# A change to a kernel

A Trainium2 kernel in raw Bass. Each change is traced through the code before it is run; then its result is given, and at the end why.

## The inputs

From the reference program:

~~~python
kernel_name = 'mk_dlrm_tower_d1_rec_r8_e8b203'
~~~

The reference program's inputs, by name, type and shape:

~~~text
dense_ctx: float32 [512, 16]
ids: int32 [512, 48]
tbl_0: float32 [1250, 32]
tbl_1: float32 [125000, 32]
tbl_2: float32 [125000, 32]
tbl_3: float32 [1000, 32]
tbl_4: float32 [125000, 32]
tbl_5: float32 [1000, 32]
tbl_6: float32 [12500, 32]
tbl_7: float32 [1000, 32]
tbl_8: float32 [1250, 32]
tbl_9: float32 [12500, 32]
tbl_10: float32 [1250, 32]
tbl_11: float32 [125000, 32]
tbl_12: float32 [1250, 32]
tbl_13: float32 [1000, 32]
tbl_14: float32 [12500, 32]
tbl_15: float32 [1000, 32]
tbl_16: float32 [1250, 32]
tbl_17: float32 [1000, 32]
tbl_18: float32 [1250, 32]
tbl_19: float32 [1250, 32]
tbl_20: float32 [1250, 32]
tbl_21: float32 [1000, 32]
tbl_22: float32 [12500, 32]
tbl_23: float32 [125000, 32]
tbl_24: float32 [1000, 32]
tbl_25: float32 [12500, 32]
tbl_26: float32 [1000, 32]
tbl_27: float32 [125000, 32]
tbl_28: float32 [1000, 32]
tbl_29: float32 [1000, 32]
tbl_30: float32 [1250, 32]
tbl_31: float32 [12500, 32]
tbl_32: float32 [12500, 32]
tbl_33: float32 [12500, 32]
tbl_34: float32 [1250, 32]
tbl_35: float32 [12500, 32]
tbl_36: float32 [12500, 32]
tbl_37: float32 [1000, 32]
tbl_38: float32 [1250, 32]
tbl_39: float32 [12500, 32]
tbl_40: float32 [1250, 32]
tbl_41: float32 [1250, 32]
tbl_42: float32 [1250, 32]
tbl_43: float32 [1000, 32]
tbl_44: float32 [1250, 32]
tbl_45: float32 [12500, 32]
tbl_46: float32 [12500, 32]
tbl_47: float32 [1250, 32]
W_top1: float32 [208, 512]
b_top1: float32 [512]
W_top2: float32 [512, 256]
b_top2: float32 [256]
W_top3: float32 [256, 1]
L0_rec_W0: float32 [2304, 128]
L0_rec_b0: float32 [128]
L0_rec_W1: float32 [3072, 128]
L0_rec_b1: float32 [128]
~~~

## The kernel

This version passes the check below.

~~~python
import numpy as np
from contextlib import ExitStack
import concourse.bass as bass
from concourse import mybir
F32 = mybir.dt.float32
F32R = mybir.dt.float32r
I32 = mybir.dt.int32
ALU = mybir.AluOpType
ACT = mybir.ActivationFunctionType
AX = mybir.AxisListType
B, F, K, C = 512, 48, 32, 128
HID = C // 2
DENSE = 16
N1, N2 = 512, 256
P = 128
NBLK = B // P
KT = 4
COLS = KT * P
TILES = B * K // COLS
U, V = 8, 16
NA = F // U
NBX, NBY = F // V, HID // V
MIX = NA
SHIFTS = U // 2 + 1
RIGHT = [("x", 1), ("x", 2), ("x", 0), ("x", "mix"), ("y", 0), ("y", 1), ("y", 2), ("y", 3)]
NG, NGX, NGY = len(RIGHT), NBX + 1, NBY
BANKS = 4
assert NGX % BANKS == 0 and NGY % BANKS == 0
PAIRS0 = [((0, 0), (0, 1)), ((0, 1), (2, 3)), ((1, 1), (0, 1)), ((1, 1), (2, 4)), ((2, 3), (0, MIX))]
PAIRS1 = [((NGX + b, NGX + b), (2 * i, 2 * i + 1)) for b in range(NBY) for i in range(NA // 2)]
PAIRS = PAIRS0 + PAIRS1
NP0, NP1, NP = len(PAIRS0), len(PAIRS1), len(PAIRS)
FIRST = [min(j for j in range(NP) if g in PAIRS[j][0]) for g in range(NG)]
LAST = [max(j for j in range(NP) if g in PAIRS[j][0]) for g in range(NG)]
KIND = "PDPNPDPNPDPNPDPNP"
assert len(KIND) == NP
SPLIT = [j for j in range(NP) if KIND[j] != "N"]
NATIVE = [j for j in range(NP) if KIND[j] == "N"]
RING = 6
SLOT = [j % RING for j in range(NP0)] + [j % RING for j in range(NP1)]
assert NP0 <= RING and NP1 % RING == 0
GATHERS_PER_STEP = 7
LOOP_FROM = 5
assert LOOP_FROM % 2 == 1 and TILES % 2 == 0
PE_TRANSPOSE = 3
PE_LEFT = {MIX: 9, 0: 10, 1: 11, 2: 13, 3: 13, 4: 15, 5: 15}
PE_RIGHT = [13, 14, 16, 16, 1, 4, 7, 10]
ACT_ROWS = 0
ACT_HIGH_X = 6
ACT_LEFT = {MIX: 10, 0: 14, 1: 14, 2: 16, 3: 16, 4: NP, 5: NP}
ACT_RELU0 = 8
ACT_RELU1 = 3
DVE_LOW_Y = 9
DVE_LOW_X = 7
DVE_SUM1 = 5
DVE_SUM0 = 1
DVE_LATE = 1
LEFT_ORDER = [MIX, 0, 1, 2, 3, 4, 5]
PICK_RIGHT = {0: NA + 1, 1: NA + 2, 2: NA + 3, 3: NA + 4, "mix": NA + 5}
NPICK = NA + 6
def pair_index(s, j):
    if isinstance(s, int):
        if s == 0:
            return j
        if s == TILES:
            return NP * s - NP1 + j - NP0
    return s * NP + (j - NP1)
def count(kinds, s, j):
    n0 = sum(1 for x in range(NP0) if KIND[x] in kinds)
    n1 = sum(1 for x in range(NP0, NP) if KIND[x] in kinds)
    here = sum(1 for x in range(j + 1) if KIND[x] in kinds)
    if isinstance(s, int):
        if s == 0:
            return here
        if s == TILES:
            here -= n0
    return s * (n0 + n1) + (here - n1)
def group_index(s, g):
    if isinstance(s, int):
        if s == 0:
            return g
        if s == TILES:
            return NG * s - NGY + g - NGX
    return s * NG + (g - NGY)
def before(s, j, here):
    at = s if isinstance(s, int) else LOOP_FROM
    x, y = at, j
    while x >= 0:
        y -= 1
        if y < 0:
            x, y = x - 1, NP - 1
        if x >= 0 and present(x, y) and here(y):
            return pair_index(s, j) - (pair_index(at, j) - pair_index(x, y) - 1)
    return None
def present(s, j):
    if isinstance(s, int):
        return 0 <= s <= TILES and not (s == 0 and j >= NP0) and not (s == TILES and j < NP0)
    return True
def steps(engine, step):
    for s in range(-1, LOOP_FROM):
        step(s, s // 2, s % 2)
    with engine.Fori(0, (TILES - 1 - LOOP_FROM) // 2) as i:
        step(i * 2 + LOOP_FROM, i + LOOP_FROM // 2, 1)
        step(i * 2 + LOOP_FROM + 1, i + LOOP_FROM // 2 + 1, 0)
    for s in (TILES - 1, TILES):
        step(s, s // 2, s % 2)
def has(s, lo, hi):
    return not isinstance(s, int) or lo <= s <= hi
def build(nc, ids, dense, tables, w0, b0, w1, b1, wt1, bt1, wt2, bt2, wt3, pick_c, mix_rows_c, factors_c, out):
    with ExitStack() as ctx:
        def sb(name, shape, dt):
            return ctx.enter_context(nc.sbuf_tensor(name, shape, dt))
        def pb(name, shape, dt):
            return ctx.enter_context(nc.psum_tensor(name, shape, dt))
        def sem(name):
            return ctx.enter_context(nc.semaphore(name))
        mix_rows = sb("mix_rows", [P, 2], I32)
        factors = sb("factors", [P, 2], F32)
        idx = sb("idx", [P, NBLK, F], I32)
        rows = sb("rows", [P, F, NBLK * K], F32)
        rows_t = sb("rows_t", [P, KT, P], F32)
        ident = sb("ident", [P, P], F32)
        pick = sb("pick", [P, NPICK, P], F32R)
        xs = sb("xs", [P, COLS], F32R)
        left = sb("left", [P, 2 * NA + 1, COLS], F32)
        y = sb("y", [P, 2, COLS], F32)
        ys = sb("ys", [P, 2, COLS], F32R)
        z = sb("z", [P, 2, COLS], F32)
        prod = sb("prod", [P, RING, 2, COLS], F32)
        prod_hi = sb("prod_hi", [P, RING, 2, COLS], F32R)
        prod_lo = sb("prod_lo", [P, RING, 2, COLS], F32R)
        w_full = sb("w_full", [P, max(1, len(NATIVE)), 2, C], F32)
        w_hi = sb("w_hi", [P, len(SPLIT), 2, C], F32R)
        w_lo = sb("w_lo", [P, len(SPLIT), 2, C], F32R)
        sums0 = sb("sums0", [P, TILES // 2, P], F32)
        sums1 = sb("sums1", [P, TILES // 2, P], F32)
        bias0 = sb("bias0", [P, 1], F32)
        bias1 = sb("bias1", [P, 1], F32)
        top1 = sb("top1", [P, 2, N1], F32)
        top2 = sb("top2", [P, N1 // P, N2], F32)
        top3 = sb("top3", [P, N2 // P], F32)
        tbias1 = sb("tbias1", [P, N1 // P], F32)
        tbias2 = sb("tbias2", [P, N2 // P], F32)
        dense_in = sb("dense_in", [P, NBLK, DENSE], F32)
        h_in = sb("h_in", [P, 2, B], F32)
        h1 = left[:, 0:N1 // P, :]
        h2 = left[:, NA:NA + N2 // P, :]
        y_out = z[0:1, 0, :]
        pick_f = sums1[:, 0:NPICK, :]
        w0_fg = prod[:, 0:3].rearrange("p r e c -> p (r e c)")[:, 0:NA * NBX * C] \
            .rearrange("p (a b c) -> p a b c", a=NA, b=NBX)
        w0_gf = prod[:, 3:6].rearrange("p r e c -> p (r e c)")[:, 0:NA * NBX * C] \
            .rearrange("p (a b c) -> p a b c", a=NA, b=NBX)
        w1_fh = left[:, 0:NA].rearrange("p a c -> p (a c)").rearrange("p (a b c) -> p a b c", a=NA, b=NBY)
        w0_mix = left[:, NA, 0:2 * C].rearrange("p (o c) -> p o c", o=2)
        def weight(j):
            found = []
            for g, a in zip(*PAIRS[j]):
                of, b = RIGHT[g]
                found.append(w0_mix[:, 0, :] if a == MIX else (w0_fg if of == "x" else w1_fh)[:, a, b, :])
            return found
        acc0 = pb("acc0", [P, COLS], F32)
        acc1 = pb("acc1", [P, COLS], F32)
        right = pb("right", [P, BANKS, COLS], F32)
        stage = pb("stage", [P, 2, COLS], F32)
        ids_in = sem("ids_in")
        gathered = [sem(f"gathered{m}") for m in range(NBLK)]
        w_in = sem("w_in")
        mix_in = sem("mix_in")
        mix_w_in = sem("mix_w_in")
        factors_in = sem("factors_in")
        pick_in = sem("pick_in")
        small_in = sem("small_in")
        dense_inn = sem("dense_inn")
        consts = sem("consts")
        picks = sem("picks")
        pad0 = sem("pad0")
        w_sum = sem("w_sum")
        w_his = sem("w_his")
        w_los = sem("w_los")
        dense_t = sem("dense_t")
        dense_c = sem("dense_c")
        zeroed = sem("zeroed")
        tile_in = sem("tile_in")
        rows_t_ready = sem("rows_t_ready")
        transposed = sem("transposed")
        x_hi = sem("x_hi")
        x_lo = sem("x_lo")
        left_made = sem("left_made")
        left_ready = sem("left_ready")
        right_ready = sem("right_ready")
        multiplied = sem("multiplied")
        hi_ready = sem("hi_ready")
        lo_by_dve = sem("lo_by_dve")
        lo_by_pool = sem("lo_by_pool")
        contracted = sem("contracted")
        y_ready = sem("y_ready")
        y_hi = sem("y_hi")
        y_lo = sem("y_lo")
        z_ready = sem("z_ready")
        summed0 = sem("summed0")
        summed1 = sem("summed1")
        h_ready = sem("h_ready")
        top_mm = sem("top_mm")
        top_act = sem("top_act")
        stored = sem("stored")
        block = ctx.enter_context(nc.Block())
        W_DMAS = U * (2 * NBX + NBY)
        def load_weight(engine, dst, src, u, b):
            engine.dma_start(dst[V * u:V * (u + 1), :, b, :], src[u, b]).then_inc(w_in, 16)
        @block.sync
        def _(sp):
            sp.dma_start(idx[:], ids.rearrange("(m p) f -> p m f", p=P)).then_inc(ids_in, 16)
            sp.dma_start(mix_rows[:], mix_rows_c).then_inc(mix_in, 16)
            sp.dma_start(factors[:], factors_c).then_inc(factors_in, 16)
            sp.dma_start(pick_f, pick_c).then_inc(pick_in, 16)
            for u in range(U):
                for b in range(NBX):
                    load_weight(sp, w0_fg, w0.rearrange("(a u b v) c -> u b v a c", a=NA, u=U, b=NBX), u, b)
                    load_weight(sp, w0_gf, w0.rearrange("(b v a u) c -> u b v a c", b=NBX, v=V, a=NA), u, b)
            sp.dma_start(bias0[:], b0.rearrange("(p o) -> p o", o=1)).then_inc(small_in, 16)
            sp.dma_start(bias1[:], b1.rearrange("(p o) -> p o", o=1)).then_inc(small_in, 16)
            sp.dma_start(tbias1[:], bt1.rearrange("(p n) -> p n", p=P)).then_inc(small_in, 16)
            sp.dma_start(tbias2[:], bt2.rearrange("(p n) -> p n", p=P)).then_inc(small_in, 16)
            sp.dma_start(top3[:], wt3.rearrange("(p n) o -> p (n o)", p=P)).then_inc(small_in, 16)
            sp.dma_start(top2[:], wt2.rearrange("(p n) c -> p n c", p=P)).then_inc(small_in, 16)
            sp.dma_start(top1[:, 1, :], wt1[HID:HID + P, :]).then_inc(small_in, 16)
            sp.dma_start(dense_in[:], dense.rearrange("(m p) d -> p m d", p=P)).then_inc(dense_inn, 16)
            sp.wait_ge(zeroed, 1)
            sp.dma_start(top1[HID:P, 0, :], wt1[0:HID, :]).then_inc(small_in, 16)
            sp.dma_start(top1[0:DENSE, 0, :], wt1[HID + P:HID + P + DENSE, :]).then_inc(small_in, 16)
            sp.wait_ge(top_act, 3)
            sp.dma_start(out.rearrange("b o -> o b"), y_out).then_inc(stored, 16)
            sp.wait_ge(stored, 16)
        @block.gpsimd
        def _(pool):
            def gather(m, f):
                nc.gpsimd.indirect_dma_start(
                    rows[:, f, m * K:(m + 1) * K], None, tables[f],
                    bass.IndirectOffsetOnAxis(ap=idx[:, m, f:f + 1], axis=0)).then_inc(gathered[m], 16)
            pool.wait_ge(ids_in, 16)
            nc.gpsimd.memset(ident[:], 0.0).then_inc(consts, 1)
            pool.wait_ge(consts, 1)
            nc.gpsimd.affine_select(out=ident[:], in_=ident[:], compare_op=ALU.not_equal, fill=1.0, base=0,
                                    pattern=[[-1, P]], channel_multiplier=1).then_inc(consts, 1)
            pool.wait_ge(mix_in, 16)
            for f in range(F):
                gather(0, f)
                if f in (8, 9):
                    nc.gpsimd.indirect_dma_start(
                        w0_mix[:, f - 8, :], None, w0,
                        bass.IndirectOffsetOnAxis(ap=mix_rows[:, f - 8:f - 7], axis=0)).then_inc(mix_w_in, 16)
            def step(s, gathers=()):
                pairs = [j for j in range(NP) if KIND[j] == "P" and present(s, j)]
                gathers = list(gathers)
                for j in pairs:
                    for m, f in gathers[:1]:
                        gather(m, f)
                    gathers = gathers[1:]
                    pool.wait_ge(hi_ready, count("DP", s, j))
                    nc.gpsimd.tensor_tensor(prod_lo[:, SLOT[j]], prod[:, SLOT[j]],
                                            prod_hi[:, SLOT[j]].bitcast(F32), ALU.subtract) \
                        .then_inc(lo_by_pool, 1)
                for m, f in gathers:
                    gather(m, f)
            def admit():
                pool.sem_inc(tile_in, 1)
            pool.wait_ge(gathered[0], 16 * F)
            for t in range(P // (KT * NBLK)):
                admit()
            tiles_per_block = TILES // NBLK
            queue = [(m, f) for m in range(1, NBLK) for f in range(F)]
            last_gather_step = (NBLK - 1) * tiles_per_block
            for s in range(last_gather_step):
                m = s // tiles_per_block + 1
                mine = [q for q in queue if q[0] == m][:GATHERS_PER_STEP]
                queue = [q for q in queue if q not in mine]
                step(s, mine)
                if s % tiles_per_block == tiles_per_block - 2:
                    pool.wait_ge(gathered[m], 16 * F)
                    for t in range(tiles_per_block):
                        admit()
            assert not queue
            with pool.Fori(last_gather_step, TILES) as s:
                step(s)
            step(TILES)
        @block.tensor
        def _(pe):
            pe.wait_ge(consts, 2)
            pe.wait_ge(dense_inn, 16)
            for m in range(NBLK):
                last = nc.tensor.transpose(acc0[0:DENSE, m * P:(m + 1) * P], dense_in[:, m, :], ident[:])
            last.then_inc(dense_t, 1)
            pe.wait_ge(picks, 1)
            pe.wait_ge(w_his, 1)
            pe.wait_ge(w_los, 1)
            pe.wait_ge(dense_c, 1)
            def transpose(t):
                pe.wait_ge(rows_t_ready, t + 1)
                if has(t, 1, TILES):
                    pe.wait_ge(left_ready, t * (NA + 1) - 1)
                for k in range(KT):
                    last = nc.tensor.transpose(stage[:, 0, k * P:(k + 1) * P], rows_t[:, k, :], ident[:])
                last.then_inc(transposed, 1)
            def make_left(t, a):
                n = LEFT_ORDER.index(a)
                if n == 0:
                    pe.wait_ge(x_hi, t + 1)
                    pe.wait_ge(x_lo, t + 1)
                if n >= 2:
                    pe.wait_ge(left_ready, t * (NA + 1) + n - 1)
                elif n == 0 and has(t, 1, TILES):
                    pe.wait_ge(left_ready, t * (NA + 1))
                nc.tensor.matmul(stage[:, (1 + n) % 2, :], pick[:, a, :], xs[:], start=True, stop=True) \
                    .then_inc(left_made, 1)
            def make_right(s, par, g):
                done = before(s, FIRST[g], lambda j: any(x != g and (x - g) % BANKS == 0 for x in PAIRS[j][0]))
                if done is not None:
                    pe.wait_ge(multiplied, done)
                if g == NGX:
                    pe.wait_ge(y_hi, s)
                    pe.wait_ge(y_lo, s)
                src = xs[:] if g < NGX else ys[:, (par + 1) % 2, :]
                nc.tensor.matmul(right[:, g % BANKS, :], pick[:, PICK_RIGHT[RIGHT[g][1]], :], src,
                                 start=True, stop=True).then_inc(right_ready, 1)
            def contract(s, j):
                layer = int(j >= NP0)
                acc = (acc0, acc1)[layer][:]
                first, final = (j == 0, j == NP0 - 1) if layer == 0 else (j == NP0, j == NP - 1)
                if j == 0 and has(s, 1, TILES):
                    pe.wait_ge(y_ready, s)
                    pe.wait_ge(y_hi, s)
                if j == NP0 and has(s, 2, TILES):
                    pe.wait_ge(z_ready, s - 1)
                slot = SLOT[j]
                if KIND[j] == "N":
                    pe.wait_ge(multiplied, pair_index(s, j) + 1)
                    n = NATIVE.index(j)
                    for e in range(2):
                        last = nc.tensor.matmul(acc, w_full[:, n, e, :], prod[:, slot, e, :],
                                                start=(first and e == 0), stop=(final and e == 1))
                else:
                    n = SPLIT.index(j)
                    pe.wait_ge(hi_ready, count("DP", s, j))
                    for e in range(2):
                        nc.tensor.matmul(acc, w_hi[:, n, e, :], prod_hi[:, slot, e, :],
                                         start=(first and e == 0), stop=False)
                        nc.tensor.matmul(acc, w_lo[:, n, e, :], prod_hi[:, slot, e, :], start=False, stop=False)
                    if KIND[j] == "D":
                        pe.wait_ge(lo_by_dve, count("D", s, j))
                    else:
                        pe.wait_ge(lo_by_pool, count("P", s, j))
                    for e in range(2):
                        last = nc.tensor.matmul(acc, w_hi[:, n, e, :], prod_lo[:, slot, e, :],
                                                start=False, stop=(final and e == 1))
                last.then_inc(contracted, 1)
            def step(s, half, par):
                for j in range(NP):
                    for ahead in (0, 1):
                        t = s + ahead
                        if not has(t, 0, TILES - 1):
                            continue
                        here = j + NP * (1 - ahead)
                        if PE_TRANSPOSE == here:
                            transpose(t)
                        for a in LEFT_ORDER:
                            if PE_LEFT[a] == here:
                                make_left(t, a)
                        for g in range(NGX):
                            if PE_RIGHT[g] == here:
                                make_right(t, (par + ahead) % 2, g)
                    for g in range(NGX, NG):
                        if PE_RIGHT[g] == j and has(s, 1, TILES):
                            make_right(s, par, g)
                    if present(s, j):
                        contract(s, j)
            steps(pe, step)
            pe.wait_ge(small_in, 16 * 9)
            pe.wait_ge(h_ready, 3)
            banks = [acc0[:], acc1[:], stage[:, 0, :], stage[:, 1, :]]
            for n in range(N1 // P):
                for c in range(2):
                    last = nc.tensor.matmul(banks[n], top1[:, c, :].rearrange("p (m n) -> p n m", m=P)[:, n, :],
                                            h_in[:, c, :], start=(c == 0), stop=(c == 1))
            last.then_inc(top_mm, 1)
            pe.wait_ge(top_act, 1)
            for n in range(N2 // P):
                for c in range(N1 // P):
                    last = nc.tensor.matmul(right[:, n, :],
                                            top2[:, c, :].rearrange("p (m n) -> p n m", m=P)[:, n, :],
                                            h1[:, c, :], start=(c == 0), stop=(c == N1 // P - 1))
            last.then_inc(top_mm, 1)
            pe.wait_ge(top_act, 2)
            for c in range(N2 // P):
                last = nc.tensor.matmul(right[0:1, 2, :], top3[:, c:c + 1], h2[:, c, :],
                                        start=(c == 0), stop=(c == N2 // P - 1))
            last.then_inc(top_mm, 1)
        @block.vector
        def _(dve):
            nc.vector.memset(rows_t[:], 0.0).then_inc(pad0, 1)
            nc.vector.memset(top1[:, 0, :], 0.0)
            nc.vector.memset(h_in[:, 0, :], 0.0).then_inc(zeroed, 1)
            dve.wait_ge(pick_in, 16)
            nc.vector.tensor_copy(pick[:], pick_f).then_inc(picks, 1)
            dve.wait_ge(zeroed, 1)
            dve.wait_ge(dense_t, 1)
            nc.vector.tensor_copy(h_in[0:DENSE, 0, :], acc0[0:DENSE, :]).then_inc(dense_c, 1)
            dve.wait_ge(w_in, 16 * W_DMAS)
            for b in range(NBX):
                nc.vector.tensor_tensor(w0_fg[:, 0:2 * b + 1, b, :], w0_fg[:, 0:2 * b + 1, b, :],
                                        w0_gf[:, 0:2 * b + 1, b, :], ALU.add).then_inc(w_sum, 1)
            dve.wait_ge(mix_w_in, 32)
            nc.vector.tensor_tensor(w0_mix[:, 0, :], w0_mix[:, 0, :], w0_mix[:, 1, :], ALU.add).then_inc(w_sum, 1)
            dve.wait_ge(factors_in, 16)
            dve.wait_ge(w_sum, NBX + 1)
            for b in range(NBX):
                nc.vector.tensor_scalar(w0_fg[:, 2 * b, b, :], w0_fg[:, 2 * b, b, :], factors[:, 0:1], None,
                                        ALU.mult).then_inc(w_sum, 1)
            nc.vector.tensor_scalar(w0_mix[:, 0, :], w0_mix[:, 0, :], factors[:, 1:2], None, ALU.mult) \
                .then_inc(w_sum, 1)
            dve.wait_ge(w_his, 1)
            for n, j in enumerate(SPLIT):
                for e, w in enumerate(weight(j)):
                    last = nc.vector.tensor_tensor(w_lo[:, n, e, :], w, w_hi[:, n, e, :].bitcast(F32),
                                                   ALU.subtract)
            last.then_inc(w_los, 1)
            def low_x(t):
                dve.wait_ge(x_hi, t + 1)
                nc.vector.tensor_tensor(xs[HID:P, :], stage[0:HID, 0, :], xs[0:HID, :].bitcast(F32),
                                        ALU.subtract).then_inc(x_lo, 1)
            def low_y(s, par):
                dve.wait_ge(y_hi, s + 1)
                dve.wait_ge(y_ready, s + 1)
                nc.vector.tensor_tensor(ys[HID:P, par, :], y[0:HID, par, :], ys[0:HID, par, :].bitcast(F32),
                                        ALU.subtract).then_inc(y_lo, 1)
            def multiply(s, par, j):
                g, a = PAIRS[j]
                if j in FIRST:
                    dve.wait_ge(right_ready, group_index(s, max(g)) + 1)
                if j < NP0:
                    dve.wait_ge(left_ready, s * (NA + 1) + max(LEFT_ORDER.index(x) for x in a) + 1)
                free = before(s, j, lambda x: SLOT[x] == SLOT[j])
                if free is not None:
                    dve.wait_ge(contracted, free)
                t_par = par if j < NP0 else 1 - par
                at = [2 * NA if x == MIX else t_par * NA + x for x in a]
                x = g[0] % BANKS
                if g[0] == g[1]:
                    r = right[:, x, :].unsqueeze(1).broadcast_to([P, 2, COLS])
                else:
                    r = right[:, x:x + 2, :]
                nc.vector.tensor_tensor(prod[:, SLOT[j]], r, left[:, at[0]:at[1] + 1:at[1] - at[0], :],
                                        ALU.mult).then_inc(multiplied, 1)
            def low(s, j):
                dve.wait_ge(hi_ready, count("DP", s, j))
                nc.vector.tensor_tensor(prod_lo[:, SLOT[j]], prod[:, SLOT[j]],
                                        prod_hi[:, SLOT[j]].bitcast(F32), ALU.subtract).then_inc(lo_by_dve, 1)
            def sum_over_k(src, dst):
                return nc.vector.tensor_reduce(dst, src.rearrange("p t (k b) -> p b (t k)", k=KT), AX.X, ALU.add)
            def sum0(s, half):
                dve.wait_ge(y_ready, s)
                sum_over_k(y[HID:P], sums0[HID:P, bass.ds(half - 1, 1), :].rearrange("p o b -> p (o b)")) \
                    .then_inc(summed0, 1)
            def sum1(s, half):
                dve.wait_ge(z_ready, s - 1)
                sum_over_k(z[:], sums1[:, bass.ds(half - 1, 1), :].rearrange("p o b -> p (o b)")) \
                    .then_inc(summed1, 1)
            def step(s, half, par):
                late = []
                for j in range(NP):
                    if present(s, j):
                        multiply(s, par, j)
                    while late and (late[0] <= j - DVE_LATE or not present(s, j)):
                        low(s, late.pop(0))
                    if present(s, j) and KIND[j] == "D":
                        late.append(j)
                    if j == DVE_SUM0 and par == 0 and has(s, 2, TILES):
                        sum0(s, half)
                    if j == DVE_SUM1 and par == 1 and has(s, 3, TILES):
                        sum1(s, half)
                    if j == DVE_LOW_Y and has(s, 0, TILES - 1):
                        low_y(s, par)
                    if j == DVE_LOW_X and has(s, -1, TILES - 2):
                        low_x(s + 1)
                while late:
                    low(s, late.pop(0))
            steps(dve, step)
            per = TILES // 2 // NBLK
            dve.wait_ge(summed0, TILES // 2)
            dve.wait_ge(dense_c, 1)
            nc.vector.tensor_reduce(h_in[HID:P, 0, :].rearrange("p (m b) -> p m b", m=NBLK),
                                    sums0[HID:P].rearrange("p (m t) b -> p m b t", t=per),
                                    AX.X, ALU.add).then_inc(h_ready, 1)
            sum1(TILES + 1, TILES // 2)
            dve.wait_ge(summed1, TILES // 2)
            nc.vector.tensor_reduce(h_in[:, 1, :].rearrange("p (m b) -> p m b", m=NBLK),
                                    sums1[:].rearrange("p (m t) b -> p m b t", t=per),
                                    AX.X, ALU.add).then_inc(h_ready, 2)
        @block.scalar
        def _(act):
            for u in range(U):
                for b in range(NBY):
                    load_weight(act, w1_fh, w1.rearrange("(a u b v) c -> u b v a c", a=NA, u=U, b=NBY), u, b)
            act.wait_ge(w_sum, 2 * (NBX + 1))
            for j in range(NP):
                for e, w in enumerate(weight(j)):
                    if j in NATIVE:
                        last = nc.scalar.copy(w_full[:, NATIVE.index(j), e, :], w)
                    else:
                        last = nc.scalar.copy(w_hi[:, SPLIT.index(j), e, :], w)
            last.then_inc(w_his, 1)
            act.wait_ge(pad0, 1)
            act.wait_ge(small_in, 16 * 9)
            act.wait_ge(w_los, 1)
            def take_rows(t):
                act.wait_ge(tile_in, t + 1)
                if has(t, 1, TILES):
                    act.wait_ge(transposed, t)
                nc.scalar.copy(rows_t[:, :, 0:F],
                               rows[:, :, bass.ds(t * KT, KT)].rearrange("p f k -> p k f")) \
                    .then_inc(rows_t_ready, 1)
            def high_x(t):
                act.wait_ge(transposed, t + 1)
                if has(t, 1, TILES):
                    act.wait_ge(right_ready, group_index(t - 1, NGX - 1) + 1)
                nc.scalar.copy(xs[0:HID, :], stage[0:HID, 0, :]).then_inc(x_hi, 1)
            def store_left(t, par, a):
                n = LEFT_ORDER.index(a)
                act.wait_ge(left_made, t * (NA + 1) + n + 1)
                if a == MIX:
                    if has(t, 1, TILES):
                        act.wait_ge(multiplied, pair_index(t - 1, NP0 - 1) + 1)
                elif has(t, 2, TILES):
                    act.wait_ge(multiplied, pair_index(t - 1, NP - NA // 2 + a // 2) + 1)
                at = 2 * NA if a == MIX else par * NA + a
                nc.scalar.copy(left[:, at, :], stage[:, (1 + n) % 2, :]).then_inc(left_ready, 1)
            def high(s, j):
                act.wait_ge(multiplied, pair_index(s, j) + 1)
                nc.scalar.copy(prod_hi[:, SLOT[j]], prod[:, SLOT[j]]).then_inc(hi_ready, 1)
            def relu0(s, half, par):
                act.wait_ge(contracted, pair_index(s, NP0 - 1) + 1)
                if has(s, 2, TILES):
                    act.wait_ge(summed0, half)
                    act.wait_ge(right_ready, group_index(s - 1, NG - 1) + 1)
                    act.wait_ge(y_lo, s - 1)
                nc.scalar.activation(ys[0:HID, par, :], acc0[0:HID, :], ACT.Relu, bias=bias0[0:HID]) \
                    .then_inc(y_hi, 1)
                nc.scalar.activation(y[:, par, :], acc0[:], ACT.Relu, bias=bias0[:]).then_inc(y_ready, 1)
            def relu1(s, half, par):
                act.wait_ge(contracted, pair_index(s - 1, NP - 1) + 1)
                if has(s, 4, TILES + 1):
                    act.wait_ge(summed1, half - 1)
                nc.scalar.activation(z[:, par, :], acc1[:], ACT.Relu, bias=bias1[:]).then_inc(z_ready, 1)
            def step(s, half, par):
                for j in range(NP):
                    if KIND[j] != "N" and present(s, j):
                        high(s, j)
                    if j == ACT_RELU1 and has(s, 2, TILES):
                        relu1(s, half, par)
                    if j == ACT_RELU0 and has(s, 0, TILES - 1):
                        relu0(s, half, par)
                    for ahead in (0, 1):
                        t = s + ahead
                        if not has(t, 0, TILES - 1):
                            continue
                        here = j + NP * (1 - ahead)
                        if ACT_ROWS == here:
                            take_rows(t)
                        if ACT_HIGH_X == here:
                            high_x(t)
                        for a in LEFT_ORDER:
                            if ACT_LEFT[a] == here:
                                store_left(t, (par + ahead) % 2, a)
            steps(act, step)
            relu1(TILES + 1, (TILES + 1) // 2, (TILES + 1) % 2)
            banks = [acc0[:], acc1[:], stage[:, 0, :], stage[:, 1, :]]
            act.wait_ge(top_mm, 1)
            for n in range(N1 // P):
                last = nc.scalar.activation(h1[:, n, :], banks[n], ACT.Relu, bias=tbias1[:, n:n + 1])
            last.then_inc(top_act, 1)
            act.wait_ge(top_mm, 2)
            for n in range(N2 // P):
                last = nc.scalar.activation(h2[:, n, :], right[:, n, :], ACT.Relu, bias=tbias2[:, n:n + 1])
            last.then_inc(top_act, 1)
            act.wait_ge(top_mm, 3)
            nc.scalar.copy(y_out, right[0:1, 2, :]).then_inc(top_act, 1)
def constants():
    picks = np.zeros((P, NPICK, P), np.float32)
    mix_rows = np.zeros((P, 2), np.int32)
    factors = np.ones((P, 2), np.float32)
    def set_pick(n, p, feature):
        picks[feature, n, p] = picks[HID + feature, n, p] = 1.0
    for p in range(P):
        for a in range(NA):
            set_pick(a, p, U * a + p // V)
        for b in range(NBY):
            set_pick(PICK_RIGHT[b], p, V * b + p % V)
        d, i, block = p // (U * NBX), p // NBX % U, p % NBX
        if d < SHIFTS:
            f, g = V * block + U + i, V * block + U + (i + d) % U
            set_pick(MIX, p, f)
            set_pick(PICK_RIGHT["mix"], p, g)
            mix_rows[p] = f * F + g, g * F + f
            factors[p, 1] = 0.5 if d in (0, U // 2) else 1.0
        factors[p, 0] = 0.5 if p % V < U else 1.0
    return picks, mix_rows, factors
def kernel(**inputs):
    import concourse.bacc as bacc
    from concourse.bass_utils import run_bass_kernel_spmd
    nc = bacc.Bacc("TRN2", target_bir_lowering=False, num_devices=1)
    arrays = {}
    def put(name, a=None):
        a = np.ascontiguousarray(inputs[name] if a is None else a)
        arrays["in_" + name] = a
        return nc.dram_tensor("in_" + name, a.shape, mybir.dt.from_np(a.dtype), kind="ExternalInput").ap()
    out = nc.dram_tensor("out_y", (B, 1), F32, kind="ExternalOutput").ap()
    tables = [put(f"tbl_{f}") for f in range(F)]
    picks, mix_rows, factors = constants()
    build(nc, put("ids"), put("dense_ctx"), tables, put("L0_rec_W0"), put("L0_rec_b0"), put("L0_rec_W1"),
          put("L0_rec_b1"), put("W_top1"), put("b_top1"), put("W_top2"), put("b_top2"), put("W_top3"),
          put("picks", picks), put("mix_rows", mix_rows), put("factors", factors), out)
    r = run_bass_kernel_spmd(nc, [arrays], core_ids=[0])
    return r.results[0]["out_y"]
~~~

## The check

Each version is built for the chip and then run in the instruction-level simulator with its race detector on. The run must end, and the outputs must be finite and agree with the reference within bounds. A version can fail by a data race, a semaphore race, a deadlock, NaN or inf, wrong values, a read of memory that it has not written, or a refusal by the build. The simulator fills memory that was never written with NaN and refuses most reads of bytes that still belong to an earlier tile. The race detector takes semaphore waits and drains, with what follows from them, as order. Queue order serves between TensorE's matmuls and transposes, except in the row-tile case below; on another engine it does not order a compute instruction's write after an earlier compute instruction's read, whatever the distance. It also counts as data races, when nothing orders them, two engines on one PSUM bank and 32-partition quadrant, reads included; two matmuls from different row tiles of one tiling mode into one bank and quadrant; and two Pool instructions in which different Q7 cores both read or both write the same 16 partitions, the cores being counted from each operand's start partition. A wait on an engine's compute instruction covers its earlier compute instructions. Most reads of SBUF or PSUM bytes last written under another tensor's name are refused, padding included.

## Change 1, to the kernel above

~~~diff
--- before.py
+++ after.py
@@ -40,14 +40,18 @@
 SLOT = [j % RING for j in range(NP0)] + [j % RING for j in range(NP1)]
 assert NP0 <= RING and NP1 % RING == 0
 GATHERS_PER_STEP = 7
+ROW_BLOCKS = 2
+TPB = TILES // NBLK
+LEFTS = 3
+SP_LOOP_FROM = 3
 LOOP_FROM = 5
 assert LOOP_FROM % 2 == 1 and TILES % 2 == 0
 PE_TRANSPOSE = 3
-PE_LEFT = {MIX: 9, 0: 10, 1: 11, 2: 13, 3: 13, 4: 15, 5: 15}
+PE_MIX = 9
 PE_RIGHT = [13, 14, 16, 16, 1, 4, 7, 10]
 ACT_ROWS = 0
 ACT_HIGH_X = 6
-ACT_LEFT = {MIX: 10, 0: 14, 1: 14, 2: 16, 3: 16, 4: NP, 5: NP}
+ACT_MIX = 10
 ACT_RELU0 = 8
 ACT_RELU1 = 3
 DVE_LOW_Y = 9
@@ -55,9 +59,9 @@
 DVE_SUM1 = 5
 DVE_SUM0 = 1
 DVE_LATE = 1
-LEFT_ORDER = [MIX, 0, 1, 2, 3, 4, 5]
-PICK_RIGHT = {0: NA + 1, 1: NA + 2, 2: NA + 3, 3: NA + 4, "mix": NA + 5}
-NPICK = NA + 6
+PICK_RIGHT = {0: 0, 1: 1, 2: 2, 3: 3, "mix": 4}
+PICK_MIX = 5
+NPICK = 6
 def pair_index(s, j):
     if isinstance(s, int):
         if s == 0:
@@ -106,6 +110,8 @@
         step(s, s // 2, s % 2)
 def has(s, lo, hi):
     return not isinstance(s, int) or lo <= s <= hi
+def at_tile(dram, t):
+    return dram[bass.ds(t, 1)].rearrange("o r c -> (o r) c")
 def build(nc, ids, dense, tables, w0, b0, w1, b1, wt1, bt1, wt2, bt2, wt3, pick_c, mix_rows_c, factors_c, out):
     with ExitStack() as ctx:
         def sb(name, shape, dt):
@@ -117,12 +123,14 @@
         mix_rows = sb("mix_rows", [P, 2], I32)
         factors = sb("factors", [P, 2], F32)
         idx = sb("idx", [P, NBLK, F], I32)
-        rows = sb("rows", [P, F, NBLK * K], F32)
+        rows = sb("rows", [P, F, ROW_BLOCKS * K], F32)
         rows_t = sb("rows_t", [P, KT, P], F32)
         ident = sb("ident", [P, P], F32)
         pick = sb("pick", [P, NPICK, P], F32R)
         xs = sb("xs", [P, COLS], F32R)
-        left = sb("left", [P, 2 * NA + 1, COLS], F32)
+        x_full = sb("x_full", [HID, COLS], F32)
+        left = sb("left", [P, LEFTS * NA, COLS], F32)
+        left_mix = sb("left_mix", [P, COLS], F32)
         y = sb("y", [P, 2, COLS], F32)
         ys = sb("ys", [P, 2, COLS], F32R)
         z = sb("z", [P, 2, COLS], F32)
@@ -165,6 +173,9 @@
         stage = pb("stage", [P, 2, COLS], F32)
         ids_in = sem("ids_in")
         gathered = [sem(f"gathered{m}") for m in range(NBLK)]
+        x_stored = sem("x_stored")
+        x_saved = sem("x_saved")
+        left_in = sem("left_in")
         w_in = sem("w_in")
         mix_in = sem("mix_in")
         mix_w_in = sem("mix_w_in")
@@ -186,8 +197,8 @@
         transposed = sem("transposed")
         x_hi = sem("x_hi")
         x_lo = sem("x_lo")
-        left_made = sem("left_made")
-        left_ready = sem("left_ready")
+        mix_made = sem("mix_made")
+        mix_ready = sem("mix_ready")
         right_ready = sem("right_ready")
         multiplied = sem("multiplied")
         hi_ready = sem("hi_ready")
@@ -205,9 +216,10 @@
         top_act = sem("top_act")
         stored = sem("stored")
         block = ctx.enter_context(nc.Block())
+        x_dram = nc.dram_tensor("x_dram", (TILES, F, COLS), F32, kind="Internal").ap()
         W_DMAS = U * (2 * NBX + NBY)
         def load_weight(engine, dst, src, u, b):
-            engine.dma_start(dst[V * u:V * (u + 1), :, b, :], src[u, b]).then_inc(w_in, 16)
+            engine.dma_start(dst[u:P:U, :, b, :], src[u, b]).then_inc(w_in, 16)
         @block.sync
         def _(sp):
             sp.dma_start(idx[:], ids.rearrange("(m p) f -> p m f", p=P)).then_inc(ids_in, 16)
@@ -229,6 +241,24 @@
             sp.wait_ge(zeroed, 1)
             sp.dma_start(top1[HID:P, 0, :], wt1[0:HID, :]).then_inc(small_in, 16)
             sp.dma_start(top1[0:DENSE, 0, :], wt1[HID + P:HID + P + DENSE, :]).then_inc(small_in, 16)
+            def save(t):
+                sp.wait_ge(x_stored, t + 1)
+                sp.dma_start(at_tile(x_dram, t), x_full[0:F, :]).then_inc(x_saved, 16)
+            def copy_left(t):
+                sp.wait_ge(x_saved, 16 * t + 16)
+                if has(t, 1, TILES):
+                    sp.wait_ge(left_in, 16 * V * t)
+                if has(t, LEFTS, TILES):
+                    sp.wait_ge(multiplied, pair_index(t - LEFTS + 1, NP - 1) + 1)
+                for v in range(V):
+                    sp.dma_start(left[U * v:U * (v + 1), bass.ds(t % LEFTS * NA, NA), :],
+                                 at_tile(x_dram, t).rearrange("(a u) c -> u a c", u=U)).then_inc(left_in, 16)
+            for t in range(SP_LOOP_FROM):
+                save(t)
+                copy_left(t)
+            with sp.Fori(SP_LOOP_FROM, TILES) as t:
+                save(t)
+                copy_left(t)
             sp.wait_ge(top_act, 3)
             sp.dma_start(out.rearrange("b o -> o b"), y_out).then_inc(stored, 16)
             sp.wait_ge(stored, 16)
@@ -236,7 +266,7 @@
         def _(pool):
             def gather(m, f):
                 nc.gpsimd.indirect_dma_start(
-                    rows[:, f, m * K:(m + 1) * K], None, tables[f],
+                    rows[:, f, m % ROW_BLOCKS * K:(m % ROW_BLOCKS + 1) * K], None, tables[f],
                     bass.IndirectOffsetOnAxis(ap=idx[:, m, f:f + 1], axis=0)).then_inc(gathered[m], 16)
             pool.wait_ge(ids_in, 16)
             nc.gpsimd.memset(ident[:], 0.0).then_inc(consts, 1)
@@ -266,19 +296,20 @@
             def admit():
                 pool.sem_inc(tile_in, 1)
             pool.wait_ge(gathered[0], 16 * F)
-            for t in range(P // (KT * NBLK)):
+            for t in range(TPB):
                 admit()
-            tiles_per_block = TILES // NBLK
             queue = [(m, f) for m in range(1, NBLK) for f in range(F)]
-            last_gather_step = (NBLK - 1) * tiles_per_block
+            last_gather_step = (NBLK - 1) * TPB
             for s in range(last_gather_step):
-                m = s // tiles_per_block + 1
+                m = s // TPB + 1
                 mine = [q for q in queue if q[0] == m][:GATHERS_PER_STEP]
                 queue = [q for q in queue if q not in mine]
+                if mine and mine[0][1] == 0 and m >= ROW_BLOCKS:
+                    pool.wait_ge(rows_t_ready, (m - ROW_BLOCKS + 1) * TPB)
                 step(s, mine)
-                if s % tiles_per_block == tiles_per_block - 2:
+                if s % TPB == TPB - 2:
                     pool.wait_ge(gathered[m], 16 * F)
-                    for t in range(tiles_per_block):
+                    for t in range(TPB):
                         admit()
             assert not queue
             with pool.Fori(last_gather_step, TILES) as s:
@@ -298,21 +329,19 @@
             def transpose(t):
                 pe.wait_ge(rows_t_ready, t + 1)
                 if has(t, 1, TILES):
-                    pe.wait_ge(left_ready, t * (NA + 1) - 1)
+                    pe.wait_ge(x_stored, t)
+                    pe.wait_ge(x_hi, t)
+                    pe.wait_ge(x_lo, t)
                 for k in range(KT):
                     last = nc.tensor.transpose(stage[:, 0, k * P:(k + 1) * P], rows_t[:, k, :], ident[:])
                 last.then_inc(transposed, 1)
-            def make_left(t, a):
-                n = LEFT_ORDER.index(a)
-                if n == 0:
-                    pe.wait_ge(x_hi, t + 1)
-                    pe.wait_ge(x_lo, t + 1)
-                if n >= 2:
-                    pe.wait_ge(left_ready, t * (NA + 1) + n - 1)
-                elif n == 0 and has(t, 1, TILES):
-                    pe.wait_ge(left_ready, t * (NA + 1))
-                nc.tensor.matmul(stage[:, (1 + n) % 2, :], pick[:, a, :], xs[:], start=True, stop=True) \
-                    .then_inc(left_made, 1)
+            def make_mix(t):
+                pe.wait_ge(x_hi, t + 1)
+                pe.wait_ge(x_lo, t + 1)
+                if has(t, 1, TILES):
+                    pe.wait_ge(mix_ready, t)
+                nc.tensor.matmul(stage[:, 1, :], pick[:, PICK_MIX, :], xs[:], start=True, stop=True) \
+                    .then_inc(mix_made, 1)
             def make_right(s, par, g):
                 done = before(s, FIRST[g], lambda j: any(x != g and (x - g) % BANKS == 0 for x in PAIRS[j][0]))
                 if done is not None:
@@ -363,9 +392,8 @@
                         here = j + NP * (1 - ahead)
                         if PE_TRANSPOSE == here:
                             transpose(t)
-                        for a in LEFT_ORDER:
-                            if PE_LEFT[a] == here:
-                                make_left(t, a)
+                        if PE_MIX == here:
+                            make_mix(t)
                         for g in range(NGX):
                             if PE_RIGHT[g] == here:
                                 make_right(t, (par + ahead) % 2, g)
@@ -433,24 +461,33 @@
                 dve.wait_ge(y_ready, s + 1)
                 nc.vector.tensor_tensor(ys[HID:P, par, :], y[0:HID, par, :], ys[0:HID, par, :].bitcast(F32),
                                         ALU.subtract).then_inc(y_lo, 1)
-            def multiply(s, par, j):
+            def multiply(s, lb, j):
                 g, a = PAIRS[j]
                 if j in FIRST:
                     dve.wait_ge(right_ready, group_index(s, max(g)) + 1)
-                if j < NP0:
-                    dve.wait_ge(left_ready, s * (NA + 1) + max(LEFT_ORDER.index(x) for x in a) + 1)
+                if j == 0:
+                    dve.wait_ge(left_in, 16 * V * (s + 1))
+                if MIX in a:
+                    dve.wait_ge(mix_ready, s + 1)
                 free = before(s, j, lambda x: SLOT[x] == SLOT[j])
                 if free is not None:
                     dve.wait_ge(contracted, free)
-                t_par = par if j < NP0 else 1 - par
-                at = [2 * NA if x == MIX else t_par * NA + x for x in a]
+                if MIX in a:
+                    for e in range(2):
+                        last = nc.vector.tensor_tensor(
+                            prod[:, SLOT[j], e, :], right[:, g[e] % BANKS, :],
+                            left_mix[:] if a[e] == MIX else one(left, lb[0] * NA + a[e]), ALU.mult)
+                    last.then_inc(multiplied, 1)
+                    return
                 x = g[0] % BANKS
                 if g[0] == g[1]:
                     r = right[:, x, :].unsqueeze(1).broadcast_to([P, 2, COLS])
                 else:
                     r = right[:, x:x + 2, :]
-                nc.vector.tensor_tensor(prod[:, SLOT[j]], r, left[:, at[0]:at[1] + 1:at[1] - at[0], :],
-                                        ALU.mult).then_inc(multiplied, 1)
+                two = left[:, bass.ds(lb[j >= NP0] * NA + a[0], 2, a[1] - a[0]), :]
+                nc.vector.tensor_tensor(prod[:, SLOT[j]], r, two, ALU.mult).then_inc(multiplied, 1)
+            def one(tensor, n):
+                return tensor[:, bass.ds(n, 1), :].rearrange("p o c -> p (o c)")
             def low(s, j):
                 dve.wait_ge(hi_ready, count("DP", s, j))
                 nc.vector.tensor_tensor(prod_lo[:, SLOT[j]], prod[:, SLOT[j]],
@@ -467,9 +504,10 @@
                     .then_inc(summed1, 1)
             def step(s, half, par):
                 late = []
+                lb = (s % LEFTS, (s + LEFTS - 1) % LEFTS)
                 for j in range(NP):
                     if present(s, j):
-                        multiply(s, par, j)
+                        multiply(s, lb, j)
                     while late and (late[0] <= j - DVE_LATE or not present(s, j)):
                         low(s, late.pop(0))
                     if present(s, j) and KIND[j] == "D":
@@ -517,23 +555,21 @@
                 if has(t, 1, TILES):
                     act.wait_ge(transposed, t)
                 nc.scalar.copy(rows_t[:, :, 0:F],
-                               rows[:, :, bass.ds(t * KT, KT)].rearrange("p f k -> p k f")) \
+                               rows[:, :, bass.ds(t % (ROW_BLOCKS * TPB) * KT, KT)].rearrange("p f k -> p k f")) \
                     .then_inc(rows_t_ready, 1)
             def high_x(t):
                 act.wait_ge(transposed, t + 1)
                 if has(t, 1, TILES):
                     act.wait_ge(right_ready, group_index(t - 1, NGX - 1) + 1)
                 nc.scalar.copy(xs[0:HID, :], stage[0:HID, 0, :]).then_inc(x_hi, 1)
-            def store_left(t, par, a):
-                n = LEFT_ORDER.index(a)
-                act.wait_ge(left_made, t * (NA + 1) + n + 1)
-                if a == MIX:
-                    if has(t, 1, TILES):
-                        act.wait_ge(multiplied, pair_index(t - 1, NP0 - 1) + 1)
-                elif has(t, 2, TILES):
-                    act.wait_ge(multiplied, pair_index(t - 1, NP - NA // 2 + a // 2) + 1)
-                at = 2 * NA if a == MIX else par * NA + a
-                nc.scalar.copy(left[:, at, :], stage[:, (1 + n) % 2, :]).then_inc(left_ready, 1)
+                if has(t, 1, TILES):
+                    act.wait_ge(x_saved, 16 * t)
+                nc.scalar.copy(x_full[:], stage[0:HID, 0, :]).then_inc(x_stored, 1)
+            def store_mix(t):
+                act.wait_ge(mix_made, t + 1)
+                if has(t, 1, TILES):
+                    act.wait_ge(multiplied, pair_index(t - 1, NP0 - 1) + 1)
+                nc.scalar.copy(left_mix[:], stage[:, 1, :]).then_inc(mix_ready, 1)
             def high(s, j):
                 act.wait_ge(multiplied, pair_index(s, j) + 1)
                 nc.scalar.copy(prod_hi[:, SLOT[j]], prod[:, SLOT[j]]).then_inc(hi_ready, 1)
@@ -568,9 +604,8 @@
                             take_rows(t)
                         if ACT_HIGH_X == here:
                             high_x(t)
-                        for a in LEFT_ORDER:
-                            if ACT_LEFT[a] == here:
-                                store_left(t, (par + ahead) % 2, a)
+                        if ACT_MIX == here:
+                            store_mix(t)
             steps(act, step)
             relu1(TILES + 1, (TILES + 1) // 2, (TILES + 1) % 2)
             banks = [acc0[:], acc1[:], stage[:, 0, :], stage[:, 1, :]]
@@ -591,18 +626,16 @@
     def set_pick(n, p, feature):
         picks[feature, n, p] = picks[HID + feature, n, p] = 1.0
     for p in range(P):
-        for a in range(NA):
-            set_pick(a, p, U * a + p // V)
         for b in range(NBY):
-            set_pick(PICK_RIGHT[b], p, V * b + p % V)
+            set_pick(PICK_RIGHT[b], p, V * b + p // U)
         d, i, block = p // (U * NBX), p // NBX % U, p % NBX
         if d < SHIFTS:
             f, g = V * block + U + i, V * block + U + (i + d) % U
-            set_pick(MIX, p, f)
+            set_pick(PICK_MIX, p, f)
             set_pick(PICK_RIGHT["mix"], p, g)
             mix_rows[p] = f * F + g, g * F + f
             factors[p, 1] = 0.5 if d in (0, U // 2) else 1.0
-        factors[p, 0] = 0.5 if p % V < U else 1.0
+        factors[p, 0] = 0.5 if p // U < U else 1.0
     return picks, mix_rows, factors
 def kernel(**inputs):
     import concourse.bacc as bacc
~~~

### Trace

1. Hunks in order.
- Constants: `ROW_BLOCKS=2`, `TPB=8`, `LEFTS=3`, `NPICK=6`; `PE_MIX=9`, `ACT_MIX=10`.
- `at_tile`: DRAM tile view.
- SBUF: `rows` halved; new `x_full`, `left_mix`; `left` 13→18 slots.
- Semaphores `x_stored`, `x_saved`, `left_in`, `mix_made`, `mix_ready`; `x_dram`.
- `load_weight` writes partitions `u:P:U`.
- SP: `save`, `copy_left` into `left` slots `t%3*6..+6`.
- Pool: `rows` ring, `rows_t_ready` wait.
- PE: new `transpose` waits; `make_mix` into `stage[:,1]`.
- DVE: `multiply` on `lb`, `left_in`, `mix_ready`.
- ACT: ring read, `x_full` copy out of `stage[:,0]`, `store_mix`.
- `constants()`: p = 8v+u.

2. SBUF bytes per partition. `rows` drops 24576→12288, `pick` 6144→3072; `left` grows 26624→36864, `x_full` and `left_mix` add 2048 each. Net −15360+14336 = −1024, so it fits. `pick_f` is `sums1[:,0:6]`, inside 16 rows.

3. Layout. `dst[u:P:U]` puts v on partition 8v+u. `copy_left` writes partitions `8v..8v+7` with `(a u) c -> u a c`, so partition 8v+u of slot a holds feature 8a+u. Right picks use `V*b + p//U` = 16b+v; `factors[p,0]` uses v<8. All four agree. The partition step sits in dim 0 of a DMA operand; the Trainium skill (DMA: Bandwidth & Descriptors) warns of partition steps in later dims, and this step is not in one.

4. Aliases of `left`: `w1_fh` is slots 0..5, `w0_mix` is slot 6. Are the weights consumed before `copy_left(0)` writes 0..5? It waits `x_saved>=16` ← `x_stored>=1` ← ACT's `high_x(0)`, after `act.wait_ge(w_los, 1)`; `w_los` follows DVE's `w_his` wait and its last weight read. Closed. `copy_left(1)` writes 6..11 behind the same chain. Every byte stays under the name `left`.

5. `x_full`. `high_x(t)` waits `x_saved >= 16t` before rewriting it; `save(t)` waits `x_stored >= t+1`. Can two saves be in flight on `x_saved`? `copy_left(t)` waits `x_saved >= 16t+16` before SP reaches `save(t+1)`, so only one. `save(t+1)` needs ACT's `x_stored` t+2, issued after ACT's wait for 16(t+1). Rows 48..63 of `stage` come from the zeroed `rows_t` columns, written.

6. `left_in`, 16 DMAs × 16 = 256 per tile. SP: `wait_ge(left_in, 256t)` before issuing tile t. DVE: `multiply(s,0)` waits `256(s+1)`. Can tile s+1's increments help meet DVE's wait? SP issues tile s+1 only after `left_in >= 256(s+1)`, when only tiles 0..s had been issued. The value 256(s+1) is therefore reached only by tiles 0..s complete. The value passes through that boundary exactly, so no mix of increments meets it early.

7. Slot reuse. Tile t's slots are read in step t (j<5, `lb[0]`) and step t+1 (j≥5, `lb[1]` = t%3). `copy_left(t)` overwrites tile t−3, last read in step t−2, j=16. The wait is `multiplied >= pair_index(t-2,16)+1`; t=3: 17+4+1 = 22 = 5+17, the end of step 1. t=31: 29·17+5 = 498. `multiplied` still rises once per pair, the mix pair included. Correct. In `sp.Fori`, `pair_index` of an expression gives `s*17+4`, valid for s≥1. `bass.ds(.., 2, a[1]-a[0])` with a=(2,4) takes slots 2 and 4.

8. PSUM bank of `stage[:,0]`. `stage` is two banks, one per index. Readers after `transpose(t)`: ACT `copy(xs[0:HID], stage[0:HID,0])` → `x_hi`; the new ACT `copy(x_full, stage[0:HID,0])` → `x_stored`; DVE `low_x(t)`: `wait_ge(x_hi, t+1)`, then `tensor_tensor(xs[HID:P], stage[0:HID,0,:], ...)`. Is DVE's read ordered against ACT's second read? `x_hi` is incremented by the first copy only. `low_x` waits on nothing else directly. ACT's second copy waits only `x_saved >= 16t` for t≥1, and nothing for t=0.

9. Is there an indirect order, t=0 (step −1)? DVE in step −1: no pair is present, so after `w_los` its only instruction is `low_x(0)` at j=7, with the single wait `x_hi>=1`. ACT in step −1: `take_rows(0)`, then `high_x(0)`: wait `transposed>=1`, copy one, copy two. ACT never waits on `x_lo` before copy two, and DVE never waits on `x_stored`. Once `x_hi` reaches 1, both engines are free to read partitions 0..63 (quadrants 0 and 1) of the same bank. The Trainium skill (PSUM — Partial Sum Buffer) states that a ScalarE read with a VectorE read on one bank and quadrant raises a collision, and the check counts it as a data race, reads included. In the passing version ACT's next read of that bank was `store_left` n=1, behind `left_made`, which followed PE's `x_lo` wait; that order has no counterpart here.

10. Later tiles. For t≥1, `x_saved >= 16t` derives from `x_stored` t, earlier than `x_hi` t+1, so it carries nothing about `low_x(t)`. DVE's waits before `low_x(t)` in step t−1 (j≤7): `left_in >= 256t` covers `x_stored` t only; `right_ready` for groups up to 4 and `contracted` concern work before. The unordered pair recurs on every tile.

11. Remaining PE waits. `transpose(t)` waits `x_stored`, `x_hi`, `x_lo` ≥ t: all three readers of `stage[:,0]` for tile t−1. `make_mix(t)` waits `mix_ready>=t` before rewriting `stage[:,1]`; `store_mix(t)` waits `mix_made` and the previous mix multiply. The removed `make_left` n=0 carried the `x_hi`/`x_lo` waits for `make_right` at 13..16; `make_mix` at 9 keeps them ahead on PE. `xs` overwrite in `high_x(t)` waits `right_ready` of group 3 of t−1, after `make_mix(t−1)` in PE order.

12. `rows` ring. Block m=2 reuses columns 0..31; the wait is `rows_t_ready >= 8`, meaning tiles 0..7 taken; m=3 waits 16. At s=8 `take_rows(7)` ran in step 6, so no cycle. Read index `t%16*4`: t=16 → 0, t=31 → 60..63, within 64.

13. Deadlock. `multiply(s,0)` needs `copy_left(s)`, which needs `high_x(s)` (step s−1, j=6) and the end of step s−2 multiplies; both precede. `high_x(t)` needs `save(t−1)`, behind `copy_left(t−2)`, needing step t−4. No cycle. Tail: `h1`, `h2` in slots 0..3, 6..7 are written after `top_mm`, downstream of all multiplies and of `left_in` 8192.

14. Weighing. Space, layout, semaphore counts and progress close. The one fault found is the unordered ACT and DVE reads of `stage[0:HID,0]`, present in step −1 for tile 0 on every schedule, since no wait links them. It comes before any output. A refusal of the partition-strided DMA or of register-indexed operands is possible but not shown by the printed lines. The forecast is a PSUM bank conflict reported as a data race.

Verdict before the run: it fails with a data race (chance of passing: 5 in 100).

### Result

The version failed with a data race.

~~~text
PsumBankConflict: PSUM bank conflict (core 0): DVE READ(stage) and the earlier Activation READ(stage) both use PSUM bank 6, partitions 0-31, and nothing orders them: the earlier instruction is Activation instruction #69 and engine DVE is only synchronized with Activation instructions through #68.
Prior Instruction I-3648 : ACT TensorCopy out=[dt.float32@x_full_set:[[512, 64], [1, 512]]] in=[dt.float32@stage_set:[[1024, 64], [1, 512]]]  update:S[x_stored]++1
Current Instruction I-2853 : DVE TensorTensor wait:S[x_hi]>=1 out=[dt.float32r@xs_set+32768:[[512, 64], [1, 512]]] in=[dt.float32@stage_set:[[1024, 64], [1, 512]], dt.float32@xs_set:[[512, 64], [1, 512]]] op=AluOpType.subtract  update:S[x_lo]++1
~~~

## Trying a fix

Steps 8 and 9 already found it: Activation #69 is the `x_full` copy (`x_stored`), `x_hi` covers only #68, and DVE's `low_x` reads bank 6, partitions 0-31. `low_x` must wait for `x_stored`; that also covers `x_hi` on every tile and keeps ACT free of `x_lo`.

~~~diff
--- before.py
+++ after.py
@@ -454,5 +454,5 @@
             last.then_inc(w_los, 1)
             def low_x(t):
-                dve.wait_ge(x_hi, t + 1)
+                dve.wait_ge(x_stored, t + 1)
                 nc.vector.tensor_tensor(xs[HID:P, :], stage[0:HID, 0, :], xs[0:HID, :].bitcast(F32),
                                         ALU.subtract).then_inc(x_lo, 1)
~~~

`x_stored` at t+1 puts both ACT reads before `low_x(t)`, and the next ones follow `transposed`, behind PE's `x_lo` wait. No cycle is added: the second copy needs `x_saved` 16t, and DVE's earlier `left_in` wait for tile t-1 already implies that. No space or count changes. The remaining risk is a fault hidden later, in the `left` slot reuse, the DMA counts or the loop-indexed copies; recounting them shows none. Chance of passing: 85 in 100.

The patched version passed the check.

The pass confirms that waiting for `x_stored` in `low_x` orders the two bank reads; that a chip would agree is not shown, since the patched version was not run on one. It cures the fault and keeps all of the change. It gives up starting `low_x` once `x_hi` has risen: DVE now waits for the `x_full` copy. That copy's `x_saved` wait holds back nothing more, since DVE's earlier `left_in` wait already implies it.

## Why change 1 failed

The rule is the check's: two engines may not use one PSUM bank and quadrant without an order, even when both only read. The Trainium skill (PSUM — Partial Sum Buffer) agrees.

Before the change, ScalarE's next read of the bank sat in `store_left`, behind `left_made` and PE's `x_lo` wait in `make_left`.

On a chip the run would go wrong whenever the reads overlap: `PSUM_COLLISION`, status 1004 and wrong data for colliding readers (not run).

The trace in hindsight. Steps 8 and 9 decided it, and both hold: they named the unordered pair that the run reported.

Step 10 left out DVE's `hi_ready` wait in `low` and its waits on `mix_ready`, `y_ready` and `z_ready`. The last `hi_ready` wait before `low_x` covers `high(s, 5)` (`high(0, 1)` in step 0), which precedes `high_x` at j=6, and the other three cover ScalarE work from earlier still, so the conclusion stands. The first run reported tile 0 only, so the recurrence on later tiles was not shown by itself.

The doubt in step 14 is settled for the build: the `u:P:U` DMA and the register-indexed operands were accepted, since the version reached the simulator. The patched version leaves the layout of step 3 as it was and agrees with the reference there. Its pass also agrees with the steps that found space, counts, slot reuse and progress in order; no second fault appeared.

To carry over. When a change adds a ScalarE or VectorE access to a PSUM tile after the instruction that raises a semaphore, list every other engine that this semaphore releases onto the same bank and quadrant. Check that each such access is ordered before or after the new one, even when both sides only read.
